# A change to a kernel

A Trainium2 kernel in Tile for eight cores. Each change is traced through the code before it is run; then its result is given, and at the end why.

## The inputs

From the reference program:

~~~python
kernel_name = 'mk_prb_d1_jaxref_r4_aa847f'
_drawn_inputs = setup_float32
def setup_float32(seed: int=0):
    np.random.seed(seed)
    _w = jnp.asarray
    def _L0_attn_setup():
        import jax, jax.numpy as jnp
        import numpy as np
        import math
        THETA = 500.0
        SCALE = 1.0
        NUM_HEADS = 16
        def apply_rope(t, theta=THETA, scale=SCALE):
            D = t.shape[-1]
            L = t.shape[-2]
            half = D // 2
            freqs = 1.0 / theta ** (jnp.arange(half, dtype=jnp.float32) / half)
            angles = scale * jnp.arange(L, dtype=jnp.float32)[:, None] * freqs[None, :]
            cos = jnp.cos(angles)
            sin = jnp.sin(angles)
            t1, t2 = (t[..., :half], t[..., half:])
            return jnp.concatenate([t1 * cos - t2 * sin, t1 * sin + t2 * cos], axis=-1)
        key = jax.random.key(0)
        k1, k2, k3 = jax.random.split(key, 3)
        B, L, Dm = (2, 1024, 256)
        x = jax.random.normal(k1, (B, L, Dm), dtype=jnp.float32)
        w_qkv = jax.random.normal(k2, (Dm, 3 * Dm), dtype=jnp.float32) * (1.0 / math.sqrt(Dm))
        b_qkv = jnp.zeros((3 * Dm,), dtype=jnp.float32)
        w_out = jax.random.normal(k3, (Dm, Dm), dtype=jnp.float32) * (1.0 / math.sqrt(Dm))
        b_out = jnp.zeros((Dm,), dtype=jnp.float32)
        return {'x': x, 'w_qkv': w_qkv, 'b_qkv': b_qkv, 'w_out': w_out, 'b_out': b_out}
    _L0_attn_in = _L0_attn_setup()
    def _L0_ffn_setup():
        import jax, jax.numpy as jnp
        import numpy as np
        B, S, D, T = (4, 1024, 256, 8)
        key = jax.random.key(0)
        k1, k2, k3, k4 = jax.random.split(key, 4)
        x = jax.random.normal(k1, (B, S, D), dtype=jnp.float32)
        tile_sigs = jax.random.normal(k2, (T, D), dtype=jnp.float32)
        bound = 1.0 / np.sqrt(D)
        W = jax.random.uniform(k3, (T, D, D), minval=-bound, maxval=bound, dtype=jnp.float32)
        b = jax.random.uniform(k4, (T, D), minval=-bound, maxval=bound, dtype=jnp.float32)
        return {'x': x, 'tile_sigs': tile_sigs, 'W': W, 'b': b}
    _L0_ffn_in = _L0_ffn_setup()
    _d = {'L0_attn_x': _L0_attn_in['x'], 'L0_attn_w_qkv': _L0_attn_in['w_qkv'], 'L0_attn_b_qkv': _L0_attn_in['b_qkv'], 'L0_attn_w_out': _L0_attn_in['w_out'], 'L0_attn_b_out': _L0_attn_in['b_out'], 'L0_ffn_tile_sigs': _L0_ffn_in['tile_sigs'], 'L0_ffn_W': _L0_ffn_in['W'], 'L0_ffn_b': _L0_ffn_in['b']}
    _x0 = _d['L0_attn_x']
    _d['L0_attn_x'] = jax.random.normal(jax.random.fold_in(jax.random.key(0), 1), (2, 2048, 256), dtype=_x0.dtype)
    del _x0
    return _d
def setup_float32(seed=0):
    import zlib
    import numpy as np
    out = dict(_drawn_inputs(seed))
    spreads = {'L0_attn_b_qkv': (0.0, 0.1), 'L0_attn_b_out': (0.0, 0.1)}
    factors = {}
    for name, (base, spread) in spreads.items():
        noise = np.random.default_rng([zlib.crc32(name.encode()), seed]).standard_normal(out[name].shape)
        drawn = base * np.exp(spread * noise) if base else spread * noise
        out[name] = jnp.asarray(drawn.astype(out[name].dtype))
    for name, factor in factors.items():
        out[name] = (out[name] * factor).astype(out[name].dtype)
    return out
def setup_inputs():
    return {k: jnp.asarray(v).astype(jnp.bfloat16) for k, v in setup_float32(0).items()}
~~~

## The kernel

This version passes the check below.

~~~python
import numpy as np
import ml_dtypes
from contextlib import ExitStack
import concourse.bass as bass
import concourse.tile as tile
from concourse import mybir
from concourse.replica_groups import get_cc_xor_peer_info
dt = mybir.dt
A = mybir.AluOpType
AF = mybir.ActivationFunctionType
BF = dt.bfloat16
F32 = dt.float32
PSUM = bass.MemoryType.PSUM
ET = mybir.EngineType
L = 2048
D = 256
H = 16
NCH = 4
QB = 256
NQB = 2
def input_shard_spec():
    return {"L0_attn_x": ("core_a", None, None)}
def _rope_table():
    half = 8
    freqs = (1.0 / np.float32(500.0) ** (np.arange(half, dtype=np.float32) / np.float32(half))).astype(np.float32)
    ang = (np.arange(L, dtype=np.float32)[:, None] * freqs[None, :]).astype(np.float32)
    cos, sin = np.cos(ang), np.sin(ang)
    i = np.arange(128) % 8
    blk = (np.arange(128) % 32) // 8
    tab = np.empty((NCH, 128, 512), np.float32)
    for g in range(NCH):
        tok = np.concatenate([g * 512 + 4 * np.arange(128) + j for j in range(4)])
        c, s = cos[tok].T[i], sin[tok].T[i]
        b = blk[:, None]
        tab[g] = np.where(b < 2, c, np.where(b == 2, s, -s))
    return tab.astype(ml_dtypes.bfloat16)
def _rope_sum():
    m = np.zeros((128, 128), np.float32)
    for s in range(4):
        for i in range(8):
            for ob, ibs in ((0, (0, 3)), (1, (1, 2)), (2, (1, 2)), (3, (0, 3))):
                for ib in ibs:
                    m[32 * s + 8 * ib + i, 32 * s + 8 * ob + i] = 1.0
    return m.astype(ml_dtypes.bfloat16)
def kernel(tc, ins, outs):
    nc = tc.nc
    x = ins["L0_attn_x"][0]
    wqkv = ins["L0_attn_w_qkv"]
    bqkv = ins["L0_attn_b_qkv"]
    wout = ins["L0_attn_w_out"]
    bout = ins["L0_attn_b_out"]
    sigs = ins["L0_ffn_tile_sigs"]
    W = ins["L0_ffn_W"]
    fb = ins["L0_ffn_b"]
    out = outs[0]
    tk_d = nc.inline_tensor(_rope_table(), name="ropetab")
    cm = np.zeros((128, 256), np.float32)
    cm[:, 0:128] = np.eye(128)
    cm = cm.astype(ml_dtypes.bfloat16)
    cm[:, 128:256] = _rope_sum()
    cm_d = nc.inline_tensor(cm, name="cmats")
    iota_d = nc.inline_tensor(np.tile(np.arange(8, dtype=np.float32), (128, 1)), name="iota8")
    with ExitStack() as es:
        cp = es.enter_context(tc.tile_pool(name="const", bufs=1))
        wk = es.enter_context(tc.tile_pool(name="work", bufs=2))
        pp = es.enter_context(tc.tile_pool(name="pbuf", bufs=4))
        ps = es.enter_context(tc.tile_pool(name="ps", bufs=2, space=PSUM))
        pa = es.enter_context(tc.tile_pool(name="pa", bufs=2, space=PSUM))
        pacc = es.enter_context(tc.tile_pool(name="pacc", bufs=1, space=PSUM))
        def aux(shape=(128, 512), dtype=F32):
            return pa.tile(list(shape), dtype, name="aux", tag="aux")
        pid = nc.sync.partition_id()
        xs = [cp.tile([128, 4, D], BF, name=f"xs{g}") for g in range(NCH)]
        tk = [cp.tile([128, 512], BF, name=f"tk{g}") for g in range(NCH)]
        chunk = [(pid + g) % 4 for g in range(NCH)]
        def load_x(g):
            nc.sync.dma_start(out=xs[g][:], in_=x[bass.ds(chunk[g] * 512, 512), :].rearrange("(p j) d -> p j d", j=4))
        def load_tk(g):
            nc.sync.dma_start(out=tk[g][:], in_=tk_d[bass.ds(chunk[g], 1), :, :][0])
        cmt = cp.tile([128, 256], BF, name="cmt")
        ident = cmt[:, 0:128]
        rsum = cmt[:, 128:256]
        wq_s = cp.tile([128, 2, 768], BF, name="wq_s")
        bq1 = cp.tile([1, 768], BF, name="bq1")
        load_x(0)
        nc.scalar.dma_start(out=wq_s[:], in_=wqkv[:, :].rearrange("(c p) n -> p c n", p=128))
        nc.scalar.dma_start(out=cmt[:], in_=cm_d[:, :])
        load_tk(0)
        nc.sync.dma_start(out=bq1[:], in_=bqkv[:].unsqueeze(0))
        ones = cp.tile([128, 128], BF, name="ones_s")
        nc.vector.memset(ones[:], 1.0)
        mhalf = cp.tile([128, 4], F32, name="mhalf")
        nc.gpsimd.memset(mhalf[:], -0.5)
        for g in range(1, NCH):
            load_x(g)
            load_tk(g)
        sg_s = cp.tile([8, D], BF, name="sg_s")
        nc.sync.dma_start(out=sg_s[:], in_=sigs[:, :])
        iota = cp.tile([128, 8], F32, name="iota_s")
        nc.sync.dma_start(out=iota[:], in_=iota_d[:, :])
        wo = cp.tile([128, 2, D], BF, name="wo")
        nc.sync.dma_start(out=wo[:], in_=wout[:, :].rearrange("(c p) n -> p c n", p=128))
        w2 = cp.tile([128, 2, 8, D], BF, name="w2")
        for c in range(2):
            nc.sync.dma_start(out=w2[:, c], in_=W[:, c * 128:(c + 1) * 128, :].rearrange("t p e -> p t e"))
        fb_s = cp.tile([128, 8 * D], BF, name="fb_s")
        bo_s = cp.tile([128, D], BF, name="bo_s")
        bo1 = cp.tile([1, D], BF, name="bo1")
        vt = [cp.tile([128, 4, H, 32], BF, name=f"vt{g}") for g in range(NCH)]
        kT = [cp.tile([128, 4, 512], BF, name=f"kT{g}") for g in range(NCH)]
        qT = [cp.tile([128, 512], BF, name=f"qT{c}") for c in range(4)]
        xnT = [cp.tile([128, 2, 512], BF, name=f"xnT{g}") for g in range(NCH)]
        mv0 = cp.tile([128, 4, 2], F32, name="mv0")
        bcol = cp.tile([128, 8], F32, name="bcol")
        wE = cp.tile([128, 2, 2, H, 2, 16], BF, name="wE")
        bE = cp.tile([1, 2, H, 2, 16], BF, name="bE")
        def dup_view(t, off):
            return t[:, off:off + 256].rearrange("p (h i) -> p h i", h=H).unsqueeze(2).to_broadcast([t.shape[0], H, 2, 16])
        for dc in range(2):
            nc.vector.tensor_copy(wE[:, dc, 1], dup_view(wq_s[:, dc], 256))
            nc.scalar.copy(wE[:, dc, 0], dup_view(wq_s[:, dc], 0))
        for w in range(2):
            nc.gpsimd.tensor_copy(bE[:, w], dup_view(bq1, 256 * w))
        wEf = wE[:].rearrange("p c w h a i -> p c w (h a i)")
        bEf = bE[:].rearrange("p w h a i -> p w (h a i)")
        def ln(g, fast):
            st = wk.tile([128, 4, 6], F32, name="st")
            mv = mv0 if g == 0 else wk.tile([128, 4, 2], F32, name="mv")
            for j in range(4):
                nc.vector.bn_stats(st[:, j], xs[g][:, j])
            for j in range(4):
                nc.vector.bn_aggr(mv[:, j], st[:, j])
            ve = wk.tile([128, 4], F32, name="ve")
            nc.gpsimd.tensor_scalar(ve[:], mv[:, :, 1], 1.0, 1e-5, A.mult, A.add)
            rstd = wk.tile([128, 4], F32, name="rstd")
            nc.gpsimd.tensor_tensor(rstd[:], ve[:], mhalf[:], A.pow)
            xn = wk.tile([128, 4, D], BF, name="xn")
            if fast:
                for j in range(4):
                    nc.vector.tensor_scalar(xn[:, j], xs[g][:, j], mv[:, j, 0:1], rstd[:, j:j + 1], A.subtract, A.mult)
            else:
                nm = wk.tile([128, 4], F32, name="nm")
                nc.gpsimd.tensor_tensor(nm[:], mv[:, :, 0], rstd[:], A.mult)
                nc.gpsimd.tensor_scalar(nm[:], nm[:], -1.0, 0.0, A.mult, A.add)
                for j in range(4):
                    nc.gpsimd.tensor_scalar(xn[:, j], xs[g][:, j], rstd[:, j:j + 1], nm[:, j:j + 1], A.mult, A.add)
            return xn
        def transp(dst, src):
            tp = aux((128, 2, 4, 128), BF)
            for c in range(2):
                for j in range(4):
                    nc.tensor.transpose(tp[:, c, j], src[:, j, c * 128:(c + 1) * 128], ident)
            nc.vector.tensor_copy(dst[:].rearrange("p c t -> p (c t)"), tp[:].rearrange("p c j t -> p (c j t)"))
        def proj_k(g, c):
            kp = aux()
            for dc in range(2):
                nc.tensor.matmul(kp[:], wEf[:, dc, 1, 128 * c:128 * (c + 1)], xnT[g][:, dc], start=dc == 0, stop=dc == 1)
            nc.vector.scalar_tensor_tensor(kT[g][:, c], kp[:], bcol[:, 4 + c:5 + c], tk[g][:], A.add, A.mult)
        def proj_q(c):
            qp = aux()
            for dc in range(2):
                nc.tensor.matmul(qp[:], wEf[:, dc, 0, 128 * c:128 * (c + 1)], xnT[0][:, dc], start=dc == 0, stop=dc == 1)
            qu = wk.tile([128, 512], BF, name="qu")
            nc.vector.scalar_tensor_tensor(qu[:], qp[:], bcol[:, c:c + 1], tk[0][:], A.add, A.mult)
            q2 = aux()
            nc.tensor.matmul(q2[:], rsum, qu[:], start=True, stop=True)
            if c < 2:
                nc.scalar.copy(qT[c][:], q2[:])
            else:
                nc.vector.tensor_copy(qT[c][:], q2[:])
        def proj_v(g, jp):
            vp = aux((128, 2, 256))
            for jj in range(2):
                j = 2 * jp + jj
                for dc in range(2):
                    nc.tensor.matmul(vp[:, jj], xnT[g][:, dc, j * 128:(j + 1) * 128], wq_s[:, dc, 512:768], start=dc == 0, stop=dc == 1)
            nc.vector.tensor_copy(vt[g][:, 2 * jp:2 * jp + 2, :, 0:16], vp[:].rearrange("p j (h i) -> p j h i", h=H))
        def vones(g):
            nc.gpsimd.memset(vt[g][:, :, :, 16:32], 1.0)
        def bias_cols():
            bp = aux((128, 8))
            for w in range(2):
                for c in range(4):
                    nc.tensor.matmul(bp[:, 4 * w + c:4 * w + c + 1], bEf[:, w, 128 * c:128 * (c + 1)], ones[0:1, 0:1], start=True, stop=True)
            nc.vector.tensor_copy(bcol[:], bp[:])
        base = cp.tile([128, 4, D], F32, name="base")
        oh = cp.tile([128, 4, 8], F32, name="oh")
        sT = cp.tile([128, 2, 8], BF, name="sT")
        xT = cp.tile([128, 2, 512], BF, name="xT")
        nmean = cp.tile([128, 4], F32, name="nmean")
        ssum = cp.tile([128, 8], F32, name="ssum")
        def ffn_sign():
            nc.gpsimd.memset(fb_s[:], 0.0)
            nc.gpsimd.memset(bo_s[:], 0.0)
            nc.sync.dma_start(out=fb_s[0:1, :], in_=fb[:, :].flatten().unsqueeze(0))
            nc.sync.dma_start(out=bo1[:], in_=bout[:].unsqueeze(0))
            sgn = wk.tile([8, D], BF, name="sgn")
            sgl = wk.tile([8, D], BF, name="sgl")
            nc.vector.tensor_scalar(sgn[:], sg_s[:], 0.0, None, A.is_gt)
            nc.vector.tensor_scalar(sgl[:], sg_s[:], 0.0, None, A.is_lt)
            nc.vector.tensor_tensor(sgn[:], sgn[:], sgl[:], A.subtract)
            sp = aux((128, 2, 8), BF)
            for c in range(2):
                nc.tensor.transpose(sp[:, c], sgn[:, c * 128:(c + 1) * 128], ident[0:8, 0:8])
            nc.vector.tensor_copy(sT[:], sp[:])
        def ffn_route():
            rp = aux((128, 5, 8))
            for c in range(2):
                nc.tensor.matmul(rp[:, 4], ones[:], sT[:, c], start=c == 0, stop=c == 1)
            for j in range(4):
                for c in range(2):
                    nc.tensor.matmul(rp[:, j], xT[:, c, j * 128:(j + 1) * 128], sT[:, c], start=c == 0, stop=c == 1)
            nc.vector.tensor_copy(ssum[:], rp[:, 4])
            nc.vector.tensor_scalar(nmean[:], mv0[:, :, 0], -1.0, None, A.mult)
            for j in range(4):
                sc = wk.tile([128, 8], F32, name="sc")
                nc.vector.scalar_tensor_tensor(sc[:], ssum[:], nmean[:, j:j + 1], rp[:, j], A.mult, A.add)
                m8 = wk.tile([128, 8], F32, name="m8")
                i8 = wk.tile([128, 8], dt.uint32, name="i8")
                nc.vector.max_with_indices(m8[:], i8[:], sc[:])
                fi = wk.tile([128, 1], F32, name="fi")
                nc.vector.tensor_copy(fi[:], i8[:, 0:1])
                nc.vector.tensor_scalar(oh[:, j], iota[:], fi[:], None, A.is_equal)
        def ffn_part(j, q):
            yp = aux((128, 2, 256))
            t0 = 2 * q
            for dc in range(2):
                nc.tensor.matmul(yp[:], xnT[0][:, dc, j * 128:(j + 1) * 128], w2[:, dc, t0:t0 + 2], start=dc == 0, stop=False)
            nc.tensor.matmul(yp[:], ones[:], fb_s[:, t0 * 256:(t0 + 2) * 256], start=False, stop=True)
            for u in range(2):
                t = t0 + u
                prev = xs[0][:, j] if t == 0 else base[:, j]
                nc.vector.scalar_tensor_tensor(base[:, j], yp[:, u], oh[:, j, t:t + 1], prev, A.mult, A.add)
        def out_bias():
            bvp = aux((128, 2))
            for c in range(2):
                nc.tensor.matmul(bvp[:, c:c + 1], bq1[:, 512 + 128 * c:640 + 128 * c], ones[0:1, 0:1], start=True, stop=True)
            bvc = wk.tile([128, 2], BF, name="bvc")
            nc.vector.tensor_copy(bvc[:], bvp[:])
            bop = aux((1, 256))
            for c in range(2):
                nc.tensor.matmul(bop[:], bvc[:, c:c + 1], wo[:, c], start=c == 0, stop=c == 1)
            nc.vector.tensor_tensor(bo_s[0:1, :], bop[:], bo1[:], A.add)
        def attn_unit(b, g, c, jp, sp):
            sc = ps.tile([128, 1024], F32, name="slot", tag="slot")
            for t in range(2):
                for u in range(2):
                    s = 2 * sp + u
                    j = 2 * jp + t
                    nc.tensor.matmul(
                        sc[:, u * 512 + t * 256:u * 512 + (t + 1) * 256],
                        kT[g][32 * s:32 * s + 32, c, j * 128:(j + 1) * 128],
                        qT[c][32 * s:32 * s + 32, b * QB:(b + 1) * QB],
                        start=True, stop=True, tile_position=(32 * s, 0))
            p = pp.tile([128, 1024], BF, name="pexp")
            nc.scalar.activation(p[:], sc[:], AF.Exp, scale=0.25)
            return p
        def attn_pv(acc, p, b, g, c, jp, sp):
            for t in range(2):
                for u in range(2):
                    s = 2 * sp + u
                    j = 2 * jp + t
                    nc.tensor.matmul(
                        acc[32 * s:32 * s + 32, c * 256:(c + 1) * 256],
                        vt[g][:, j, 4 * c + s],
                        p[:, u * 512 + t * 256:u * 512 + (t + 1) * 256],
                        start=(g == 0 and jp == 0 and t == 0 and c % 2 == 0),
                        stop=(g == NCH - 1 and jp == 1 and t == 1),
                        tile_position=(0, 32 * s), skip_group_check=True)
        oN = {}
        def norm_c(acc, b, c):
            aS = wk.tile([128, 256], BF, name="aS")
            nc.vector.tensor_copy(aS[:], acc[:, c * 256:(c + 1) * 256])
            tp = aux((128, 2, 128), BF)
            for h in range(2):
                nc.tensor.transpose(tp[:, h], aS[:, h * 128:(h + 1) * 128], ident)
            tv = tp[:].rearrange("p h (s e) -> p h s e", s=4)
            rl = wk.tile([128, 2, 4], F32, name="rl")
            nc.vector.reciprocal(rl[:], tv[:, :, :, 16])
            if c == 0:
                oN[b] = wk.tile([128, 2, 4, 4, 16], BF, name="oN")
            nc.vector.tensor_tensor(oN[b][:, :, c], tv[:, :, :, 0:16], rl[:].unsqueeze(3).to_broadcast([128, 2, 4, 16]), A.mult)
        oT = {}
        def back_t(b, cc):
            tp = aux((128, 2, 128), BF)
            for h in range(2):
                nc.tensor.transpose(tp[:, h], oN[b][:, h, 2 * cc:2 * cc + 2].rearrange("p c s i -> p (c s i)"), ident)
            if cc == 0:
                oT[b] = wk.tile([128, 2, 2, 128], BF, name="oT")
            nc.vector.tensor_copy(oT[b][:, cc], tp[:])
        res = [cp.tile([128, 2, D], BF, name=f"res{b}") for b in range(NQB)]
        recv = [cp.tile([128, 8, 2 * D], BF, name=f"recv{b}") for b in range(NQB)]
        ov = out.rearrange("b l d -> (b l) d").rearrange("(r p j) d -> p r j d", r=8, j=4)
        def out_proj(b):
            op = aux((128, 2, 256))
            for t in range(2):
                for cc in range(2):
                    nc.tensor.matmul(op[:, t], oT[b][:, cc, t], wo[:, cc], start=cc == 0, stop=False)
                nc.tensor.matmul(op[:, t], ones[:], bo_s[:], start=False, stop=True)
                nc.vector.tensor_tensor(res[b][:, t], op[:, t], base[:, 2 * b + t], A.add)
        def send(b):
            with tc.collective(replica_groups=[list(range(8))], shared_outs=[recv[b][:]], sems=1, stream=f"s{b}") as cc:
                for arm in tc.SwitchCoreId([ET.Pool, ET.SP]):
                    rank = arm.logical % 8
                    node = arm.node_id_4
                    if rank:
                        peer = get_cc_xor_peer_info(arm.logical, rank, node_id_4=node)
                        cc.remote_dma(recv[b][:, rank], res[b][:].rearrange("p t d -> p (t d)"), remote_sem=cc.sems[0],
                                      pid=peer.peer_pid, routing_id=peer.peer_routing_id, dma_engine_mask=peer.peer_dma_mask)
                    else:
                        cc.wait_entry_barrier(synchronizes=[])
                        nc.sync.dma_start(out=ov[:, 0, 2 * b:2 * b + 2, :], in_=res[b][:])
                        tot = 0
                        for r in range(1, 8):
                            tot += bin(get_cc_xor_peer_info(arm.logical + r, r, node_id_4=node).peer_dma_mask).count("1")
                        cc.wait_inc(cc.sems[0], tot, acquire=[recv[b][:]])
                        nc.sync.dma_start(out=ov[:, 1:8, 2 * b:2 * b + 2, :],
                                          in_=recv[b][:, 1:8].rearrange("p r (t d) -> p r t d", t=2))
        xn0 = ln(0, True)
        transp(xnT[0], xn0)
        bias_cols()
        proj_k(0, 0)
        proj_q(0)
        vones(0)
        steps = []
        def chunk_steps(g):
            box = {}
            steps.append(lambda: box.update(xn=ln(g, False)))
            steps.append(lambda: vones(g))
            steps.append(lambda: transp(xnT[g], box["xn"]))
            for c in range(4):
                steps.append(lambda c=c: proj_k(g, c))
                if c % 2:
                    steps.append(lambda c=c: proj_v(g, c // 2))
        units = [(b, g, c, jp, sp) for b in range(NQB) for g in range(NCH) for c in range(4) for jp in range(2) for sp in range(2)]
        pend = []
        acc = {}
        def retire(item):
            p, uu = item
            b, g, c, jp, sp = uu
            if b not in acc:
                acc[b] = pacc.tile([128, 1024], F32, name="acc")
            attn_pv(acc[b], p, *uu)
            if g == NCH - 1 and jp == 1 and sp == 1:
                norm_c(acc[b], b, c)
                if c % 2:
                    back_t(b, c // 2)
                if c == 3:
                    out_proj(b)
                    send(b)
        for n, uu in enumerate(units):
            b, g, c, jp, sp = uu
            if b == 0 and g == 0 and jp == 0 and sp == 0:
                if c == 0:
                    proj_v(0, 0)
                    proj_v(0, 1)
                    for cn in range(1, 4):
                        steps.append(lambda c=cn: proj_k(0, c))
                        steps.append(lambda c=cn: proj_q(c))
                    chunk_steps(1)
            if b == 0 and g < 3 and g > 0 and c == 0 and jp == 0 and sp == 0:
                chunk_steps(g + 1)
            if b == 0 and g == 3 and c == 0 and jp == 0 and sp == 0:
                steps.append(ffn_sign)
                steps.append(lambda: transp(xT, xs[0]))
                steps.append(out_bias)
                steps.append(ffn_route)
                for j in range(4):
                    for q in range(4):
                        steps.append(lambda j=j, q=q: ffn_part(j, q))
            p = attn_unit(*uu)
            pend.append((p, uu))
            if len(pend) > 2:
                retire(pend.pop(0))
            if steps:
                steps.pop(0)()
            last_of_chunk = b == 0 and g < 3 and c == 3 and jp == 1 and sp == 1
            last_of_c = b == 0 and g == 0 and jp == 1 and sp == 1
            if last_of_chunk:
                while steps:
                    steps.pop(0)()
        while pend:
            retire(pend.pop(0))
~~~

## The check

Each version is built for the chip and then run in the instruction-level simulator with its race detector on. The run must end, and the outputs must be finite and agree with the reference within bounds. A version can fail by a data race, a semaphore race, a deadlock, NaN or inf, wrong values, a read of memory that it has not written, or a refusal by the build. The simulator fills memory that was never written with NaN and refuses most reads of bytes that still belong to an earlier tile. Tile gives a tile its slot at its first write; tiles of one tag take their slots in the order in which the code first writes them, while other ready work may be reordered; a deadlock over slots is found when the kernel is built.

## Change 1, to the kernel above

~~~diff
--- before.py
+++ after.py
@@ -63,7 +63,7 @@
     with ExitStack() as es:
         cp = es.enter_context(tc.tile_pool(name="const", bufs=1))
         wk = es.enter_context(tc.tile_pool(name="work", bufs=2))
-        pp = es.enter_context(tc.tile_pool(name="pbuf", bufs=4))
+        pp = es.enter_context(tc.tile_pool(name="pbuf", bufs=7))
         ps = es.enter_context(tc.tile_pool(name="ps", bufs=2, space=PSUM))
         pa = es.enter_context(tc.tile_pool(name="pa", bufs=2, space=PSUM))
         pacc = es.enter_context(tc.tile_pool(name="pacc", bufs=1, space=PSUM))
@@ -103,8 +103,9 @@
         w2 = cp.tile([128, 2, 8, D], BF, name="w2")
         for c in range(2):
             nc.sync.dma_start(out=w2[:, c], in_=W[:, c * 128:(c + 1) * 128, :].rearrange("t p e -> p t e"))
-        fb_s = cp.tile([128, 8 * D], BF, name="fb_s")
-        bo_s = cp.tile([128, D], BF, name="bo_s")
+        fb9 = cp.tile([128, D], BF, name="fb9")
+        ohx = cp.tile([128, 4, 128], BF, name="ohx")
+        ohT = cp.tile([128, 4, 128], BF, name="ohT")
         bo1 = cp.tile([1, D], BF, name="bo1")
         vt = [cp.tile([128, 4, H, 32], BF, name=f"vt{g}") for g in range(NCH)]
         kT = [cp.tile([128, 4, 512], BF, name=f"kT{g}") for g in range(NCH)]
@@ -190,9 +191,10 @@
         nmean = cp.tile([128, 4], F32, name="nmean")
         ssum = cp.tile([128, 8], F32, name="ssum")
         def ffn_sign():
-            nc.gpsimd.memset(fb_s[:], 0.0)
-            nc.gpsimd.memset(bo_s[:], 0.0)
-            nc.sync.dma_start(out=fb_s[0:1, :], in_=fb[:, :].flatten().unsqueeze(0))
+            nc.gpsimd.memset(fb9[:], 0.0)
+            nc.gpsimd.memset(ohx[:], 0.0)
+            nc.gpsimd.memset(ohx[:, :, 0:1], 1.0)
+            nc.sync.dma_start(out=fb9[1:9, :], in_=fb[:, :])
             nc.sync.dma_start(out=bo1[:], in_=bout[:].unsqueeze(0))
             sgn = wk.tile([8, D], BF, name="sgn")
             sgl = wk.tile([8, D], BF, name="sgl")
@@ -221,12 +223,17 @@
                 fi = wk.tile([128, 1], F32, name="fi")
                 nc.vector.tensor_copy(fi[:], i8[:, 0:1])
                 nc.vector.tensor_scalar(oh[:, j], iota[:], fi[:], None, A.is_equal)
+                nc.vector.tensor_scalar(ohx[:, j, 1:9], iota[:], fi[:], None, A.is_equal)
+        def ffn_oht():
+            op = aux((128, 4, 128), BF)
+            for j in range(4):
+                nc.tensor.transpose(op[:, j], ohx[:, j], ident)
+            nc.vector.tensor_copy(ohT[:], op[:])
         def ffn_part(j, q):
             yp = aux((128, 2, 256))
             t0 = 2 * q
             for dc in range(2):
-                nc.tensor.matmul(yp[:], xnT[0][:, dc, j * 128:(j + 1) * 128], w2[:, dc, t0:t0 + 2], start=dc == 0, stop=False)
-            nc.tensor.matmul(yp[:], ones[:], fb_s[:, t0 * 256:(t0 + 2) * 256], start=False, stop=True)
+                nc.tensor.matmul(yp[:], xnT[0][:, dc, j * 128:(j + 1) * 128], w2[:, dc, t0:t0 + 2], start=dc == 0, stop=dc == 1)
             for u in range(2):
                 t = t0 + u
                 prev = xs[0][:, j] if t == 0 else base[:, j]
@@ -240,7 +247,7 @@
             bop = aux((1, 256))
             for c in range(2):
                 nc.tensor.matmul(bop[:], bvc[:, c:c + 1], wo[:, c], start=c == 0, stop=c == 1)
-            nc.vector.tensor_tensor(bo_s[0:1, :], bop[:], bo1[:], A.add)
+            nc.vector.tensor_tensor(fb9[0:1, :], bop[:], bo1[:], A.add)
         def attn_unit(b, g, c, jp, sp):
             sc = ps.tile([128, 1024], F32, name="slot", tag="slot")
             for t in range(2):
@@ -255,15 +262,15 @@
             p = pp.tile([128, 1024], BF, name="pexp")
             nc.scalar.activation(p[:], sc[:], AF.Exp, scale=0.25)
             return p
-        def attn_pv(acc, p, b, g, c, jp, sp):
+        def attn_pv(acc, p2, b, g, c, jp):
             for t in range(2):
-                for u in range(2):
-                    s = 2 * sp + u
-                    j = 2 * jp + t
+                j = 2 * jp + t
+                for s in range(4):
+                    u = s % 2
                     nc.tensor.matmul(
                         acc[32 * s:32 * s + 32, c * 256:(c + 1) * 256],
                         vt[g][:, j, 4 * c + s],
-                        p[:, u * 512 + t * 256:u * 512 + (t + 1) * 256],
+                        p2[s // 2][:, u * 512 + t * 256:u * 512 + (t + 1) * 256],
                         start=(g == 0 and jp == 0 and t == 0 and c % 2 == 0),
                         stop=(g == NCH - 1 and jp == 1 and t == 1),
                         tile_position=(0, 32 * s), skip_group_check=True)
@@ -296,7 +303,7 @@
             for t in range(2):
                 for cc in range(2):
                     nc.tensor.matmul(op[:, t], oT[b][:, cc, t], wo[:, cc], start=cc == 0, stop=False)
-                nc.tensor.matmul(op[:, t], ones[:], bo_s[:], start=False, stop=True)
+                nc.tensor.matmul(op[:, t], ohT[:, 2 * b + t], fb9[:], start=False, stop=True)
                 nc.vector.tensor_tensor(res[b][:, t], op[:, t], base[:, 2 * b + t], A.add)
         def send(b):
             with tc.collective(replica_groups=[list(range(8))], shared_outs=[recv[b][:]], sems=1, stream=f"s{b}") as cc:
@@ -316,6 +323,7 @@
                         cc.wait_inc(cc.sems[0], tot, acquire=[recv[b][:]])
                         nc.sync.dma_start(out=ov[:, 1:8, 2 * b:2 * b + 2, :],
                                           in_=recv[b][:, 1:8].rearrange("p r (t d) -> p r t d", t=2))
+        es.enter_context(tc.manual_schedule(engines={ET.PE}))
         xn0 = ln(0, True)
         transp(xnT[0], xn0)
         bias_cols()
@@ -325,59 +333,69 @@
         steps = []
         def chunk_steps(g):
             box = {}
-            steps.append(lambda: box.update(xn=ln(g, False)))
-            steps.append(lambda: vones(g))
-            steps.append(lambda: transp(xnT[g], box["xn"]))
+            steps.append(lambda: (box.update(xn=ln(g, False)), vones(g), transp(xnT[g], box["xn"])))
             for c in range(4):
                 steps.append(lambda c=c: proj_k(g, c))
                 if c % 2:
                     steps.append(lambda c=c: proj_v(g, c // 2))
-        units = [(b, g, c, jp, sp) for b in range(NQB) for g in range(NCH) for c in range(4) for jp in range(2) for sp in range(2)]
+        doubles = [(b, g, c, jp) for b in range(NQB) for g in range(NCH) for c in range(4) for jp in range(2)]
         pend = []
         acc = {}
         def retire(item):
-            p, uu = item
-            b, g, c, jp, sp = uu
+            p2, dd = item
+            b, g, c, jp = dd
             if b not in acc:
                 acc[b] = pacc.tile([128, 1024], F32, name="acc")
-            attn_pv(acc[b], p, *uu)
-            if g == NCH - 1 and jp == 1 and sp == 1:
-                norm_c(acc[b], b, c)
-                if c % 2:
-                    back_t(b, c // 2)
-                if c == 3:
-                    out_proj(b)
-                    send(b)
-        for n, uu in enumerate(units):
-            b, g, c, jp, sp = uu
-            if b == 0 and g == 0 and jp == 0 and sp == 0:
-                if c == 0:
-                    proj_v(0, 0)
-                    proj_v(0, 1)
+            attn_pv(acc[b], p2, *dd)
+            if g == NCH - 1 and jp == 1:
+                def fin(b=b, c=c):
+                    norm_c(acc[b], b, c)
+                    if c % 2:
+                        back_t(b, c // 2)
+                    if c == 3:
+                        out_proj(b)
+                        send(b)
+                return fin
+            return None
+        for n, dd in enumerate(doubles):
+            b, g, c, jp = dd
+            if b == 0 and c == 0 and jp == 0:
+                if g == 0:
+                    steps.append(lambda: proj_v(0, 0))
                     for cn in range(1, 4):
                         steps.append(lambda c=cn: proj_k(0, c))
                         steps.append(lambda c=cn: proj_q(c))
-                    chunk_steps(1)
-            if b == 0 and g < 3 and g > 0 and c == 0 and jp == 0 and sp == 0:
-                chunk_steps(g + 1)
-            if b == 0 and g == 3 and c == 0 and jp == 0 and sp == 0:
-                steps.append(ffn_sign)
-                steps.append(lambda: transp(xT, xs[0]))
-                steps.append(out_bias)
-                steps.append(ffn_route)
-                for j in range(4):
-                    for q in range(4):
-                        steps.append(lambda j=j, q=q: ffn_part(j, q))
-            p = attn_unit(*uu)
-            pend.append((p, uu))
-            if len(pend) > 2:
-                retire(pend.pop(0))
-            if steps:
-                steps.pop(0)()
-            last_of_chunk = b == 0 and g < 3 and c == 3 and jp == 1 and sp == 1
-            last_of_c = b == 0 and g == 0 and jp == 1 and sp == 1
-            if last_of_chunk:
-                while steps:
+                        if cn == 1:
+                            steps.append(lambda: proj_v(0, 1))
+                if g < 3:
+                    chunk_steps(g + 1)
+                else:
+                    steps.append(ffn_sign)
+                    steps.append(lambda: transp(xT, xs[0]))
+                    steps.append(out_bias)
+                    steps.append(ffn_route)
+                    steps.append(ffn_oht)
+                    for j in range(4):
+                        for q in range(4):
+                            steps.append(lambda j=j, q=q: ffn_part(j, q))
+            p0 = attn_unit(b, g, c, jp, 0)
+            fin = None
+            if len(pend) > 1:
+                fin = retire(pend.pop(0))
+            p1 = attn_unit(b, g, c, jp, 1)
+            pend.append(((p0, p1), dd))
+            if fin:
+                fin()
+            npop = 1
+            if b == 0 and g < 3:
+                left = 8 - (2 * c + jp)
+                npop = -(-len(steps) // left)
+            if b == 0 and g == 0:
+                npop = max(npop, 2)
+            for _ in range(npop):
+                if steps:
                     steps.pop(0)()
         while pend:
-            retire(pend.pop(0))
+            fin = retire(pend.pop(0))
+            if fin:
+                fin()
~~~

### Trace

1. The diff, hunk by hunk.
 - pool `pp` goes from 4 to 7 bufs (tag `pexp`, 2 KiB per partition each).
 - `fb_s` and `bo_s` go; `fb9` [128,256], `ohx` and `ohT` [128,4,128] come.
 - `ffn_sign` memsets `fb9` and `ohx` and loads `fb9[1:9]`.
 - `ffn_route` also writes `ohx[:, j, 1:9]`; `ffn_oht` is new, with one `aux` tile.
 - `ffn_part` loses its bias matmul.
 - `out_bias` writes `fb9[0:1]`.
 - `attn_pv` takes two p tiles and runs all four s.
 - `out_proj` uses `ohT[:, 2 * b + t]` and `fb9`.
 - PE gets a manual schedule.
 - The driver loop runs over 64 doubles instead of 128 units; `retire` returns `fin`; pops from `steps` follow `npop`.

2. Space. `pexp` grows by 6 KiB, the two removed tiles give back 4.5 KiB and the three new ones take 2.5 KiB. SBUF growth is about 4 KiB; PSUM pools are unchanged at 4 + 2 + 2 banks. This closes.

3. Are all rows of `fb9` and `ohx` written before the matmul? `nc.gpsimd.memset(fb9[:], 0.0)` fills all 128 rows, the DMA fills rows 1 to 8, and `out_bias` fills row 0, popped after `ffn_sign`. `ohx` is zeroed, column 0 set to 1.0, columns 1 to 8 set in `ffn_route`. After the transpose, row 0 of `ohT` is ones and rows 1 to 8 hold the one-hot vector. The product is the output bias plus the selected expert bias. `base` is built with `oh` times the projection without bias, so the expert bias enters once. The transpose output [128,4,128] bf16 is 1 KiB, within one bank, unit step, input and output both bf16. GpSimd touches only SBUF here. Closed.

4. Does the new order of `attn_pv` spoil accumulation? For g=0, jp=0, t=0, c=0 each s starts its own quadrant s of bank 0. c=1 shares that bank without a start and finds its columns clear, so it overwrites and sets the bits; c=2 starts bank 1 the same way. The Trainium skill's PSUM page says a clear covers the whole bank on the quadrants written; the c=0 clear comes before any c=1 write, since doubles retire in order. Closed by `c % 2 == 0` with `t == 0`.

5. Could `pexp` run out under PE order? `pend` holds at most two doubles, four tiles, plus `p0` before `retire`, and `p1` after it. At most five or six are in use against 7 slots. For `acc`, bufs=1: the first write of `acc[1]` is in the retire of double 32, after the `norm_c` copies of b=0 were coded. No cycle appears.

6. Are K, Q and V ready for g=0? The list at n=0 is v00, k1, q1, v01, k2, q2, k3, q3, then seven entries of `chunk_steps(1)`: 15. Pops: n=0 ceil(15/8)=2 (v00, k1); n=1 ceil(13/7)=2 (q1, v01); n=2 ceil(11/6)=2 (k2, q2); n=3 ceil(9/5)=2 (k3, q3). c=1 begins at n=2, c=2 at n=4, c=3 at n=6, all after their projections. Double 0 retires at n=2 and needs v00; double 1 at n=3 needs v01. n=4 to 7 pop the remaining seven. For g=1 and g=2, seven entries go at one a trip in eight trips. Closed, with an empty list when g=3 begins.

7. Does the FFN finish what `out_proj(0)` reads? At n=24 (b=0, g=3, c=0, jp=0) the list gets `ffn_sign`, `transp`, `out_bias`, `ffn_route`, `ffn_oht` and 16 `ffn_part` entries: 21. The `left` formula asks for `g < 3`, so `npop` stays 1 from here.
 - Pops, at the end of each trip: n=24 sign, 25 transp, 26 out_bias, 27 route, 28 oht, 29 part(0,0), 30 part(0,1), 31 part(0,2), 32 part(0,3), 33 part(1,0).
 - Retire: `pend` has one entry after n=0 and two after n=1, so trip n retires double n-2. Double 31 (b=0, g=3, c=3, jp=1) retires at n=33.
 - In trip n=33 `fin()` runs before the pop. It calls `norm_c`, `back_t`, `out_proj(0)` and `send(0)`.

8. What does `out_proj(0)` read? `base[:, 2 * b + t]` for t=0 and 1 is `base[:, 0]` and `base[:, 1]`. `base[:, 0]` is complete from n=32. `base[:, 1]` has its first writer in part(1,0), popped after `fin` in n=33; the others follow at n=34 to 36. In the former loop pops came once per unit, so b=0, g=3 alone gave 16 pops, 12 of them parts, covering j=0 to 2 in time. Halving the trips removed that margin.

9. Could Tile order the late write first? Dependencies follow the traced order: the read of `base[:, 1]` is traced before its write, so the later write becomes write-after-read and must wait. PE's fixed order does not change that. So there is no race, but the read is sure to find bytes nothing has written.

10. What shows then? `base` is a `const` tile with bufs=1, already given its slot by part(0,0), so no earlier tile's bytes are named there. Those SBUF bytes hold the NaN fill. `nc.vector.tensor_tensor(res[b][:, t], op[:, t], base[:, 2 * b + t], A.add)` with t=1 makes NaN in `res[0][:, 1]`, which goes to the output, from ranks 1 to 7 by way of rank 0.

11. Forecast. The certain fault is `out_proj(0)` reading `base[:, 1]` before any `ffn_part(1, q)`. It holds on every schedule; nothing earlier was found. The cause is a read of never-written SBUF, and with the NaN fill and no refusal for an unowned region, it should surface as NaN, with a report as an unwritten read the second possibility.

Verdict before the run: it produces NaN or inf (chance of passing: 4 in 100).

### Result

The version read memory that it had not written, or went out of bounds.

~~~text
concourse.bass_interp.WorkerFailure: Worker process crashed during simulation: 1 (exit code 1), 2 (exit code 1), 3 (exit code 1), 4 (exit code 1), 5 (exit code 1), 6 (exit code 1), 7 (exit code 1), 8 (exit code 1)
Worker 1 raised RuntimeError: Attempt to read data for sbuf tensor base_179 (id: 47) accessed memory that's uninitialized
(The other workers' errors are in this exception's `raised`, and on stderr.)
~~~

## Trying a fix

Steps 7 and 8 found this fault: worker 1's uninitialized tensor `base_179` is `base`, read by `out_proj(0)` in trip 33 before `ffn_part(1, q)`. The repair must pop 13 entries before that trip; doubling the pops for b=0, g=3 restores the per-unit rate without moving `fin`.

~~~diff
--- before.py
+++ after.py
@@ -391,5 +391,5 @@
                 left = 8 - (2 * c + jp)
                 npop = -(-len(steps) // left)
-            if b == 0 and g == 0:
+            if b == 0 and g in (0, 3):
                 npop = max(npop, 2)
             for _ in range(npop):
~~~

Trips 24 to 31 now pop 16 of the 21 entries: five preparations and eleven parts, so `base[:, 0]` and `base[:, 1]` are complete two trips before `out_proj(0)`. The last five parts follow in trips 32 to 36, far ahead of `out_proj(1)`. No space changes, and two steps in a row already happen for g=0 with two `aux` slots. A race or numeric fault hidden behind the crash is the remaining risk. Chance of passing: 90 in 100.

The patched version passed the check.

The run confirms the cure in the simulator; the patched version was not run on a chip. It gives up no part of the change, only the one-step spacing of b=0, g=3. "must pop 13 entries before that trip" is false: queuing `out_proj(0)` and `send(0)` behind the parts would also do. "complete two trips before" is miscounted: the thirteenth entry pops first in trip 30, three trips before trip 33.

## Why change 1 failed

The rule is the check's: a VectorE read of SBUF bytes that nothing has written fails. Tile follows the traced accesses, so it cannot move a writer traced later ahead of the read. Before the change, one pop per unit put the parts for j=0 and j=1 ahead of `out_proj(0)`. A chip would be harmed too: the sum for t=1 would take whatever those bytes held in place of the residual and FFN terms (not run).

The trace in hindsight. Steps 7 and 8 decided it: the pop table and "`base[:, 1]` has its first writer in part(1,0)" recount exactly. Step 7 gives only half the reason for `npop` staying 1: from n=32 on `g` is 0 again, so `g < 3` holds, and it is `b == 0` that fails. Step 10 is false in "makes NaN in `res[0][:, 1]`", and step 11 in "no refusal for an unowned region": the simulator refused the read itself, so no NaN reached the output. That part was a guess about the checker. Step 5 is loose in "five or six": the coded peak is five, four in `pend` plus `p0`, then four after `retire` and `p1`. The first result settles the doubt left in step 11 between NaN and an unwritten-read report. The pass of the patched version, which changes only the number of pops in b=0, g=3, showed no second fault.

To carry over. When a loop that drains a work queue is coarsened, tabulate the trip of each pop against the trip of each consumer of the queued results. Check whether the consumer is called before the pop in the same trip.
